# A change to a kernel

A Trainium2 kernel in Tile for eight cores. Each change is traced through the code before it is run; then its result is given, and at the end why.

## The inputs

From the reference program:

~~~python
kernel_name = 'mk_flamingo_gated_d1_seqx_r2_f8ad22'
~~~

The reference program's inputs, by name, type and shape, before any split over the cores:

~~~text
x: bfloat16 [2, 2048, 512]
ctx_1024: bfloat16 [2, 77, 512]
g_xattn: bfloat16 [1]
g_ffn: bfloat16 [1]
L0_xattn_Wq: bfloat16 [512, 512]
L0_xattn_bq: bfloat16 [512]
L0_xattn_Wk: bfloat16 [512, 512]
L0_xattn_bk: bfloat16 [512]
L0_xattn_Wv: bfloat16 [512, 512]
L0_xattn_bv: bfloat16 [512]
L0_ffn_router_gate: bfloat16 [512, 8]
L0_ffn_gate_w: bfloat16 [8, 512, 2048]
L0_ffn_up_w: bfloat16 [8, 512, 2048]
L0_ffn_down_w: bfloat16 [8, 2048, 512]
~~~

## The kernel

This version passes the check below.

~~~python
import math
import concourse.bass as bass
from concourse import mybir
from concourse.kernels.custom_comms.mesh import tile_mesh_alltoall_device
from concourse.replica_groups import get_cc_xor_peer_info
ACT = mybir.ActivationFunctionType
ALU = mybir.AluOpType
ET = mybir.EngineType
AX = mybir.AxisListType
BF = mybir.dt.bfloat16
F32 = mybir.dt.float32
I32 = mybir.dt.int32
U16 = mybir.dt.uint16
RG = [list(range(8))]
H = 512
NK = 4
NT = 4
NE = 8
CTX = 77
W = 64
CAP = 448
KEEP = 1280
XW = CAP + W
NI = 8
LG, CN, ON, MSG = 512, 528, 536, 544
E8 = ("core_a", "core_b", "hbm")
def input_shard_spec():
    return {
        "x": ("core_a", ("core_b", "hbm"), None),
        "ctx_1024": ("core_a", None, None),
    }
def kernel(tc, ins, outs):
    nc = tc.nc
    out = outs[0]
    vec, act, pool_e, pe = nc.vector, nc.scalar, nc.gpsimd, nc.tensor
    with (
        tc.sbuf_pool(name="const", bufs=1) as cp,
        tc.sbuf_pool(name="route", bufs=2) as rp,
        tc.psum_pool(name="ps", bufs=2) as psp,
    ):
        def psum(tag, dt=F32, cols=512):
            return psp.tile([128, cols], dt, name="ps_" + tag, tag=tag)
        xt = cp.tile([128, NT, H], BF, name="xt")
        gws = [cp.tile([128, NK, 1024], BF, name=f"gw{a}") for a in range(2)]
        uws = [cp.tile([128, NK, 1024], BF, name=f"uw{a}") for a in range(2)]
        dws = [cp.tile([128, NI, H], BF, name=f"dw{a}") for a in range(2)]
        x2 = cp.tile([128, NT, H], F32, name="x2")
        onehot = cp.tile([128, NT, NE * W], BF, name="onehot")
        lg = cp.tile([128, NT, NE], F32, name="lg")
        top = cp.tile([128, NT, NE], F32, name="top")
        mask = cp.tile([128, NT, NE], BF, name="mask")
        pT = cp.tile([128, NT, NK, 128], BF, name="pT")
        prT = cp.tile([128, NT, 128], BF, name="prT")
        co = cp.tile([128, NT], F32, name="co")
        vs = cp.tile([128, H], BF, name="vs")
        rt = cp.tile([128, 2, NK, NE], BF, name="rt")
        rs2 = cp.tile([128, NT], F32, name="rs2")
        ident = cp.tile([128, 128], BF, name="ident")
        ones = cp.tile([128, 128], BF, name="ones")
        before = cp.tile([128, 128], BF, name="before")
        slot = cp.tile([128, NE, W], BF, name="slot")
        lgall = cp.tile([128, NT, 8, NE], F32, name="lgall")
        cnq = cp.tile([128, NT * 8 * NE + 72], F32, name="cnq")
        nf = cp.tile([128, 1], F32, name="nf")
        flagi = cp.tile([128, 1], I32, name="flagi")
        mhalf = cp.tile([128, 1], F32, name="mhalf")
        ones_f = cp.tile([128, NE], F32, name="ones_f")
        sbufs = [cp.tile([128, CAP], BF, name=f"sil{j}") for j in range(3)]
        ubufs = [cp.tile([128, CAP], BF, name=f"upp{j}") for j in range(3)]
        ybufs = [cp.tile([128, NK, XW], BF, name=f"yT{j}") for j in range(2)]
        everys = [cp.tile([128, 8, H], BF, name=f"every{j}") for j in range(2)]
        xebufs = [cp.tile([128, NK, XW], BF, name=f"xe{j}") for j in range(4)]
        gv = ins["L0_ffn_gate_w"].rearrange("e (k p) i -> e p k i", p=128)
        uv = ins["L0_ffn_up_w"].rearrange("e (k p) i -> e p k i", p=128)
        dv = ins["L0_ffn_down_w"].rearrange("e (i p) h -> e p i h", p=128)
        pid = nc.sync.partition_id()
        pair2, half = pid & 6, pid & 1
        def load_expert(a):
            e = bass.ds(pair2 + a, 1)
            for q in range(2):
                s = slice(q * 512, (q + 1) * 512)
                c = bass.ds(half * 1024 + q * 512, 512)
                nc.sync.dma_start(out=gws[a][:, :, s], in_=gv[e, :, :, c])
                nc.sync.dma_start(out=uws[a][:, :, s], in_=uv[e, :, :, c])
            nc.sync.dma_start(out=dws[a][:], in_=dv[e, :, bass.ds(half * NI, NI), :])
        def rsqrt_var(st, rs):
            mv = rp.tile([128, 2], F32, name="mv")
            vec.bn_aggr(mv[:], st)
            ve = rp.tile([128, 1], F32, name="ve")
            vec.tensor_scalar(ve[:], mv[:, 1:2], 1e-5, None, op0=ALU.add)
            pool_e.tensor_tensor(rs, ve[:], mhalf[:], op=ALU.pow)
            return mv
        rcvs = {}
        def route(t, busy=True):
            ps = psum("a")
            pe.matmul(ps[:], prT[:CTX, t, :], vs[:CTX, :], start=True, stop=True)
            x2b = rp.tile([128, H], BF, name="x2b")
            if busy:
                vec.scalar_tensor_tensor(x2[:, t, :], ps[:], co[:, t:t + 1], xt[:, t, :], op0=ALU.mult, op1=ALU.add)
                act.copy(x2b[:], x2[:, t, :])
            else:
                vec.scalar_tensor_tensor(x2b[:], ps[:], co[:, t:t + 1], xt[:, t, :], op0=ALU.mult, op1=ALU.add)
                vec.scalar_tensor_tensor(x2[:, t, :], ps[:], co[:, t:t + 1], xt[:, t, :], op0=ALU.mult, op1=ALU.add)
            yield
            st = rp.tile([128, 6], F32, name="st")
            x2T = rp.tile([128, NK, 128], BF, name="x2T")
            if busy:
                vec.bn_stats(st[:], x2[:, t, :])
                yield
            ps = psum("a", BF)
            for k in range(NK):
                pe.transpose(ps[:, k * 128:(k + 1) * 128], x2b[:, k * 128:(k + 1) * 128], ident[:])
            act.copy(x2T[:].rearrange("p k c -> p (k c)"), ps[:])
            yield
            if not busy:
                vec.bn_stats(st[:], x2[:, t, :])
            mv = rsqrt_var(st[:], rs2[:, t:t + 1])
            if not busy:
                yield
            ps = psum("a")
            for m in range(2 * NK):
                pe.matmul(ps[:, 0:NE], x2T[:, m % NK, :], rt[:, m // NK, m % NK, :], start=(m == 0), stop=(m == 2 * NK - 1))
            vec.tensor_copy(lg[:, t, :], ps[:, 0:NE])
            vec.max(top[:, t, :], lg[:, t, :])
            vec.tensor_scalar(mask[:, t, :], lg[:, t, :], top[:, t, 1:2], None, op0=ALU.is_ge)
            yield
            ps = psum("a")
            pe.matmul(ps[:, 0:NE], before[:], mask[:, t, :], start=True, stop=True)
            pe.matmul(ps[:, NE:2 * NE], ones[:], mask[:, t, :], start=True, stop=True)
            pm = rp.tile([128, NE], BF, name="pm")
            vec.scalar_tensor_tensor(pm[:], mask[:, t, :], -128.0, ps[:, 0:NE], op0=ALU.mult, op1=ALU.add)
            snd = rp.tile([128, NE, MSG], BF, name="snd", bufs=1)
            sv = snd[:].rearrange("p (j h) m -> p j h m", h=2)
            act.copy(snd[:, :, CN:CN + NE], ps[:, None, NE:2 * NE].to_broadcast([128, NE, NE]))
            cnt2 = ps[:, NE:2 * NE].rearrange("p (a j) -> p j a", a=2)
            act.copy(sv[:, :, :, ON:ON + 2], cnt2[:, :, None, :].to_broadcast([128, NK, 2, 2]))
            yield
            oh = onehot[:, t, :].rearrange("p (e w) -> p e w", e=NE)
            vec.tensor_tensor(oh, slot[:], pm[:, :, None].to_broadcast([128, NE, W]), op=ALU.is_equal)
            yield
            xl2 = rp.tile([128, H], BF, name="xl2")
            vec.tensor_scalar(xl2[:], x2[:, t, :], mv[:, 0:1], rs2[:, t:t + 1], op0=ALU.subtract, op1=ALU.mult)
            lgm = snd[:, :, LG:LG + 2 * NE].bitcast(F32)
            vec.tensor_scalar(lgm, lg[:, t, None, :].to_broadcast([128, NE, NE]), rs2[:, t:t + 1], None, op0=ALU.mult)
            vec.memset(snd[:, :, ON + 2:MSG], 0.0)
            yield
            so = snd[:, :, 0:512].rearrange("p (j h) (a m) -> p j h a m", h=2, a=2)
            def double(k):
                s = slice(k * W, (k + 1) * W)
                vec.tensor_copy(so[:, :, 1, :, s], so[:, :, 0, :, s])
            for k in range(NK):
                ps = psum("a" if busy or k < 2 else "y")
                pe.matmul(ps[:], xl2[:, k * 128:(k + 1) * 128], onehot[:, t, :], start=True, stop=True)
                for a in range(2):
                    o = sv[:, :, 0, a * 256 + k * W:a * 256 + (k + 1) * W]
                    (vec.tensor_copy if a and not busy else act.copy)(o, ps[:, a * 256:(a + 1) * 256].rearrange("p (j w) -> p j w", j=NK))
                if k:
                    double(k - 1)
                yield
            double(NK - 1)
            rcv = rp.tile([128, NE, MSG], BF, name="rcv")
            tile_mesh_alltoall_device(tc, rcv[:].bitcast(U16), snd[:].bitcast(U16), replica_groups=RG)
            rcvs[t] = rcv
        def second_expert():
            r0 = rcvs[0]
            vec.tensor_copy(gws[1][0:1, 0, 0:1], r0[0:1, 0, 0:1])
            vec.tensor_copy(uws[1][0:1, 0, 0:1], r0[0:1, 0, 0:1])
            vec.tensor_copy(gws[1][0:1, 0, 512:513], r0[0:1, 0, 0:1])
            vec.tensor_copy(uws[1][0:1, 0, 512:513], r0[0:1, 0, 0:1])
            vec.tensor_copy(dws[1][0:1, 0, 0:1], r0[0:1, 0, 0:1])
            load_expert(1)
        def run(gen):
            for _ in gen:
                pass
        with (
            tc.sbuf_pool(name="prep", bufs=1) as pp, tc.sbuf_pool(name="front", bufs=2) as fp,
            tc.manual_schedule(engines={ET.PE, ET.Pool, ET.DVE, ET.Activation}),
        ):
            xv = ins["x"][0].rearrange("(t p) h -> p t h", p=128)
            ctx = pp.tile([128, H], BF, name="ctx")
            wk = pp.tile([128, NK, H], BF, name="wk")
            wq = pp.tile([128, NK, H], BF, name="wq")
            wv = pp.tile([128, NK, H], BF, name="wv")
            rows = pp.tile([1, 3 * H + 2], BF, name="rows")
            rtn = pp.tile([128, NK, NE], BF, name="rtn")
            nc.sync.dma_start(out=ctx[:CTX, :], in_=ins["ctx_1024"][0])
            nc.scalar.dma_start(out=rows[0:1, 0:H], in_=ins["L0_xattn_bq"][None, :])
            nc.sync.dma_start(out=wq[:], in_=ins["L0_xattn_Wq"].rearrange("(k p) h -> p k h", p=128))
            nc.scalar.dma_start(out=rows[0:1, H:2 * H], in_=ins["L0_xattn_bk"][None, :])
            nc.sync.dma_start(out=xt[:, 0, :], in_=xv[:, 0, :])
            nc.scalar.dma_start(out=rows[0:1, 2 * H:3 * H], in_=ins["L0_xattn_bv"][None, :])
            nc.sync.dma_start(out=wk[:], in_=ins["L0_xattn_Wk"].rearrange("(k p) h -> p k h", p=128))
            nc.sync.dma_start(out=xt[:, 1:NT, :], in_=xv[:, 1:NT, :])
            nc.sync.dma_start(out=wv[:], in_=ins["L0_xattn_Wv"].rearrange("(k p) h -> p k h", p=128))
            nc.sync.dma_start(out=rows[0:1, 3 * H:3 * H + 1], in_=ins["g_xattn"][None, :])
            nc.sync.dma_start(out=rows[0:1, 3 * H + 1:3 * H + 2], in_=ins["g_ffn"][None, :])
            nc.sync.dma_start(out=rtn[:], in_=ins["L0_ffn_router_gate"].rearrange("(k p) e -> p k e", p=128))
            load_expert(0)
            vec.memset(ident[:], 1.0)
            pool_e.affine_select(out=ident[:], in_=ident[:], pattern=[[-1, 128]], compare_op=ALU.is_equal, fill=0.0, base=0, channel_multiplier=1)
            vec.memset(ones[:], 1.0)
            pool_e.affine_select(out=before[:], in_=ones[:], pattern=[[1, 128]], compare_op=ALU.is_gt, fill=0.0, base=0, channel_multiplier=-1)
            vec.memset(mhalf[:], -0.5)
            vec.memset(ones_f[:], 1.0)
            for b in (*sbufs, *ubufs, *ybufs):
                vec.memset(b[:], 0.0)
            ps = psum("y")
            for _ in range(8):
                pe.matmul(ps[:, 0:CAP], ones[:], sbufs[0][:], start=True, stop=True)
            ps = psum("u")
            for m in range(2 * NK):
                pe.matmul(ps[:, m:m + 1], rows[0:1, m * 128:(m + 1) * 128], ones[0:1, 0:1], start=True, stop=True)
            bqB = pp.tile([128, NK, 128], BF, name="bqB")
            vec.tensor_copy(bqB[:], ps[:, 0:NK, None].to_broadcast([128, NK, 128]))
            bkT = pp.tile([128, NK], F32, name="bkT")
            vec.tensor_copy(bkT[:], ps[:, NK:2 * NK])
            ps = psum("g", BF)
            for k in range(NK):
                pe.transpose(ps[:, k * 128:k * 128 + CTX], ctx[:CTX, k * 128:(k + 1) * 128], ident[:CTX, :CTX])
            ctxT = pp.tile([128, NK, CTX], BF, name="ctxT")
            act.copy(ctxT[:], ps[:].rearrange("p (k c) -> p k c", k=NK)[:, :, :CTX])
            wqT = pp.tile([128, NK, H], BF, name="wqT")
            for ko in range(NK):
                ps = psum("y", BF)
                for ki in range(NK):
                    pe.transpose(ps[:, ki * 128:(ki + 1) * 128], wq[:, ki, ko * 128:(ko + 1) * 128], ident[:])
                act.copy(wqT[:, ko, :], ps[:])
            kT = pp.tile([128, NK, CTX], BF, name="kT")
            gT = pp.tile([128, NK, CTX], BF, name="gT")
            cx = cp.tile([128, 1], F32, name="cx")
            tg = cp.tile([128, 2], F32, name="tg")
            def attend(t0, n):
                ts = range(t0, t0 + n)
                mv = fp.tile([128, n, 2], F32, name=f"mv{t0}", bufs=1)
                for t in ts:
                    st = fp.tile([128, 6], F32, name=f"st{t}", bufs=1)
                    vec.bn_stats(st[:], xt[:, t, :])
                    vec.bn_aggr(mv[:, t - t0, :], st[:])
                rs = fp.tile([128, n], F32, name=f"rs{t0}", bufs=1)
                vec.tensor_scalar(rs[:], mv[:, :, 1], 1e-5, None, op0=ALU.add)
                pool_e.tensor_tensor(rs[:], rs[:], mhalf[:, 0:1].to_broadcast([128, n]), op=ALU.pow)
                if n > 1:
                    yield
                xT = fp.tile([128, n, NK, 128], BF, name=f"xT{t0}", bufs=1)
                xl = [fp.tile([128, H], BF, name=f"xln{t}", bufs=1) for t in ts]
                for t in ts:
                    i = t - t0
                    vec.tensor_scalar(xl[i][:], xt[:, t, :], mv[:, i, 0:1], rs[:, i:i + 1], op0=ALU.subtract, op1=ALU.mult)
                    yield
                    ps = psum("a", BF)
                    for k in range(NK):
                        pe.transpose(ps[:, k * 128:(k + 1) * 128], xl[i][:, k * 128:(k + 1) * 128], ident[:])
                    act.copy(xT[:, i].rearrange("p k c -> p (k c)"), ps[:])
                    yield
                ps = psum("u")
                for i in range(n):
                    o = ps[:, i * CTX:(i + 1) * CTX]
                    for k in range(NK):
                        pe.matmul(o, bqB[:, k, :], kT[:, k, :], start=(k == 0), stop=False)
                    for k in range(NK):
                        pe.matmul(o, xT[:, i, k, :], gT[:, k, :], start=False, stop=(k == NK - 1))
                sc = ps[:, 0:n * CTX].rearrange("p (i c) -> p i c", i=n)
                nm = fp.tile([128, n], F32, name=f"nm{t0}", bufs=1)
                vec.reduce_max(nm[:], sc, axis=AX.X, negate=True)
                pr = fp.tile([128, n, CTX], BF, name=f"pr{t0}", bufs=1)
                sm = fp.tile([128, n], F32, name=f"sm{t0}", bufs=1)
                for i in range(n):
                    act.activation(pr[:, i, :], sc[:, i, :], ACT.Exp, bias=nm[:, i:i + 1], accum_out=sm[:, i:i + 1])
                yield
                ps = psum("g", BF)
                for i in range(n):
                    pe.transpose(ps[:CTX, i * 128:(i + 1) * 128], pr[:, i, :], ident[:])
                act.copy(prT[:CTX, t0:t0 + n, :], ps[:CTX, 0:n * 128].rearrange("p (i c) -> p i c", i=n))
                vec.reciprocal(sm[:], sm[:])
                vec.tensor_scalar(co[:, t0:t0 + n], sm[:], cx[:, 0:1], None, op0=ALU.mult)
            at = [attend(0, 1), attend(1, 3)]
            ro = [route(0, False)]
            def a(t):
                next(at[t], None)
            def r(t):
                next(ro[t], None)
            a(0)
            pool_e.iota(slot[:], pattern=[[0, NE], [1, W]], base=-128, channel_multiplier=0, allow_small_or_imprecise_dtypes=True)
            ps = psum("g")
            for ko in range(NK):
                for ki in range(NK):
                    pe.matmul(ps[:, ko * CTX:(ko + 1) * CTX], wk[:, ki, ko * 128:(ko + 1) * 128], ctxT[:, ki, :], start=(ki == 0), stop=(ki == NK - 1))
            vec.tensor_tensor(kT[:], ps[:, 0:NK * CTX].rearrange("p (k c) -> p k c", k=NK), bkT[:, :, None].to_broadcast([128, NK, CTX]), op=ALU.add)
            a(0)
            ps = psum("g")
            for ki in range(NK):
                for ko in range(NK):
                    pe.matmul(ps[:, ki * CTX:(ki + 1) * CTX], wqT[:, ko, ki * 128:(ki + 1) * 128], kT[:, ko, :], start=(ko == 0), stop=(ko == NK - 1))
            act.copy(gT[:].rearrange("p k c -> p (k c)"), ps[:, :NK * CTX])
            a(1)
            a(0)
            ps = psum("g")
            pe.matmul(ps[:, 0:2], ones[0:1, :], rows[0:1, 3 * H:3 * H + 2], start=True, stop=True)
            for k in range(NK):
                pe.matmul(ps[:, NE:2 * NE], ones[:], rtn[:, k, :], start=(k == 0), stop=(k == NK - 1))
            act.activation(tg[:], ps[:, 0:2], ACT.Exp, scale=2.0)
            ps2 = psum("y")
            for k in range(NK):
                pe.matmul(ps2[:CTX, :], ctxT[:, k, :], wv[:, k, :], start=(k == 0), stop=False)
            pe.matmul(ps2[:CTX, :], ones[0:1, :CTX], rows[0:1, 2 * H:3 * H], start=False, stop=True)
            vec.tensor_scalar(tg[:], tg[:], 1.0, None, op0=ALU.add)
            vec.reciprocal(tg[:], tg[:])
            vec.tensor_scalar(tg[:], tg[:], -2.0, 1.0, op0=ALU.mult, op1=ALU.add)
            vec.tensor_scalar(cx[:], tg[:, 0:1], 1.0 / math.sqrt(float(H)), None, op0=ALU.mult)
            a(0)
            act.copy(vs[:CTX, :], ps2[:CTX, :])
            a(1)
            r(0)
            rm = pp.tile([128, NE], F32, name="rm")
            vec.tensor_scalar(rm[:], ps[:, NE:2 * NE], -1.0 / H, None, op0=ALU.mult)
            rc_ = pp.tile([128, NK, NE], F32, name="rc_")
            vec.tensor_tensor(rc_[:].rearrange("p k (a j) -> p k j a", a=2), rtn[:].rearrange("p k (j a) -> p k j a", a=2), rm[:, None, :].to_broadcast([128, NK, NE]).rearrange("p k (j a) -> p k j a", a=2), op=ALU.add)
            vec.tensor_copy(rt[:, 0], rc_[:])
            vec.tensor_tensor(rt[:, 1], rc_[:], rt[:, 0], op=ALU.subtract)
            r(0)
            r(0)
            a(1)
            r(0)
            a(1)
            r(0)
            r(0)
            r(0)
            a(1)
            for _ in range(5):
                r(0)
            for g_ in (*at, *ro):
                run(g_)
        with tc.sbuf_pool(name="ffn", bufs=2) as wp:
            gs = cp.tile([128, NT, NE], BF, name="gs")
            def exp_of_tanh(d, tmp):
                vec.tensor_scalar(tmp, d, -1.0, 1.0, op0=ALU.mult, op1=ALU.add)
                vec.reciprocal(tmp, tmp)
                vec.scalar_tensor_tensor(d, d, 1.0, tmp, op0=ALU.add, op1=ALU.mult)
            def gates(t0):
                ts, n = slice(t0, t0 + 2), 2
                ex = wp.tile([128, n, NE], F32, name="ex", bufs=1)
                vec.tensor_tensor(ex[:], lg[:, ts], top[:, ts, 0:1].to_broadcast([128, n, NE]), op=ALU.subtract)
                vec.tensor_tensor(ex[:], ex[:], rs2[:, ts, None].to_broadcast([128, n, NE]), op=ALU.mult)
                dn = wp.tile([128, n, NE], F32, name="dn", bufs=1)
                act.activation(ex[:], ex[:], ACT.Tanh, scale=0.5)
                yield
                exp_of_tanh(ex[:], dn[:])
                zs = wp.tile([128, n], F32, name="zs", bufs=1)
                vec.reduce_sum(zs[:], ex[:], axis=AX.X)
                gt = wp.tile([128, n, NE], F32, name="gt", bufs=1)
                vec.tensor_tensor(gt[:], ex[:], mask[:, ts], op=ALU.mult)
                s2 = wp.tile([128, n], F32, name="s2", bufs=1)
                vec.reduce_sum(s2[:], gt[:], axis=AX.X)
                den = wp.tile([128, n], F32, name="den", bufs=1)
                vec.scalar_tensor_tensor(den[:], zs[:], 1e-9, s2[:], op0=ALU.mult, op1=ALU.add)
                vec.reciprocal(den[:], den[:])
                vec.tensor_tensor(gt[:], gt[:], den[:, :, None].to_broadcast([128, n, NE]), op=ALU.mult)
                vec.tensor_scalar(gs[:, ts], gt[:], tg[:, 1:2], None, op0=ALU.mult)
            def combine_matrix(t):
                pg = wp.tile([128, NE, W], BF, name="pg")
                vec.tensor_tensor(pg[:], onehot[:, t, :].rearrange("p (e w) -> p e w", e=NE), gs[:, t, :, None].to_broadcast([128, NE, W]), op=ALU.mult)
                yield
                ps = psum("a", BF)
                pgf = pg[:].rearrange("p e w -> p (e w)")
                for j in range(NK):
                    pe.transpose(ps[:, j * 128:(j + 1) * 128], pgf[:, j * 128:(j + 1) * 128], ident[:])
                act.copy(pT[:, t].rearrange("p k c -> p (k c)"), ps[:])
            def limits():
                cn = cnq[:, 0:256].rearrange("p (t r e) -> p t r e", t=NT, r=8)
                ch = cnq[:, 256:288].rearrange("p (t e) -> p t e", t=NT)
                vec.reduce_sum(ch, cn.rearrange("p t r e -> p t e r"), axis=AX.X)
                vec.reduce_sum(cnq[:, 288:320].rearrange("p (t r) -> p t r", t=NT), cn, axis=AX.X)
                vec.reduce_sum(cnq[:, 320:328], ch.rearrange("p t e -> p e t"), axis=AX.X)
                yield
                vec.tensor_scalar(cnq[:, 256:288], cnq[:, 256:288], float(8 * W - CAP), None, op0=ALU.add)
                vec.tensor_scalar(cnq[:, 288:320], cnq[:, 288:320], float(NE * W - 256), None, op0=ALU.add)
                vec.tensor_scalar(cnq[:, 320:328], cnq[:, 320:328], float(32 * W - KEEP), None, op0=ALU.add)
                mx = wp.tile([128, 1], F32, name="mx", bufs=1)
                vec.reduce_max(mx[:], cnq[:, 0:328], axis=AX.X)
                vec.tensor_scalar(nf[:], mx[:], 0.0, None, op0=ALU.is_le)
                vec.tensor_scalar(flagi[:], mx[:], 0.0, None, op0=ALU.is_gt)
            def local_experts():
                pdv = nc.vector.partition_id()
                gd = nc.dram_tensor("gates_all", [NT, 8, NE, 128], F32)
                n = NT * 8
                with tc.sbuf_pool(name="local", bufs=1) as sp:
                    wide = [128, n, NE]
                    lx = sp.tile(wide, F32, name="lx")
                    vec.tensor_copy(lx[:].rearrange("p n (j a) -> p n j a", a=2), lgall[:].rearrange("p t r (a j) -> p (t r) j a", a=2))
                    first = sp.tile([128, NE], F32, name="first")
                    fi = sp.tile([128, NE], I32, name="fi")
                    pool_e.iota(fi[:], pattern=[[-1, NE]], base=NE, channel_multiplier=0)
                    vec.tensor_copy(first[:], fi[:])
                    rest = rp.tile([128, H], BF, name="x2b")[:].bitcast(F32).rearrange("p (n e) -> p n e", e=NE)
                    eq = rp.tile([128, NK, 128], BF, name="x2T")[:].rearrange("p k c -> p (k c)").bitcast(F32).rearrange("p (n e) -> p n e", e=NE)
                    sel = wp.tile([128, NE, W], BF, name="pg")[:].rearrange("p e w -> p (e w)").bitcast(F32).rearrange("p (n e) -> p n e", e=NE)
                    tops = [sp.tile([128, n], F32, name=f"top{j}") for j in range(2)]
                    mi = sp.tile([128, n], F32, name="mi")
                    src = lx[:]
                    for j in range(2):
                        vec.reduce_max(tops[j][:], src, axis=AX.X)
                        vec.tensor_tensor(eq, src, tops[j][:, :, None].to_broadcast(wide), op=ALU.is_equal)
                        vec.tensor_tensor(eq, eq, first[:, None, :].to_broadcast(wide), op=ALU.mult)
                        vec.reduce_max(mi[:], eq, axis=AX.X)
                        vec.tensor_tensor(eq, eq, mi[:, :, None].to_broadcast(wide), op=ALU.is_equal)
                        if j == 0:
                            vec.tensor_copy(sel, eq)
                            vec.scalar_tensor_tensor(rest, eq, -3e38, lx[:], op0=ALU.mult, op1=ALU.add)
                            src = rest
                        else:
                            vec.tensor_tensor(sel, sel, eq, op=ALU.add)
                    vec.tensor_tensor(lx[:], lx[:], tops[0][:, :, None].to_broadcast(wide), op=ALU.subtract)
                    act.activation(lx[:], lx[:], ACT.Tanh, scale=0.5)
                    exp_of_tanh(lx[:], rest)
                    z, den = (sp.tile([128, n], F32, name=q) for q in ("z", "den"))
                    vec.reduce_sum(z[:], lx[:], axis=AX.X)
                    vec.tensor_tensor(lx[:], lx[:], sel, op=ALU.mult)
                    vec.reduce_sum(den[:], lx[:], axis=AX.X)
                    vec.scalar_tensor_tensor(den[:], z[:], 1e-9, den[:], op0=ALU.mult, op1=ALU.add)
                    vec.reciprocal(den[:], den[:])
                    vec.tensor_tensor(lx[:], lx[:], den[:, :, None].to_broadcast(wide), op=ALU.mult)
                    idf = sp.tile([128, 128], F32, name="idf")
                    vec.tensor_copy(idf[:], ident[:])
                    lxf = lx[:].rearrange("p n e -> p (n e)")
                    gdf = gd[:, :, :, :].rearrange("t r e p -> (t r e) p")
                    for b in range(2):
                        ps = psum("a")
                        pe.transpose(ps[:, 0:128], lxf[:, b * 128:(b + 1) * 128], idf[:])
                        gt_ = sp.tile([128, 128], F32, name=f"gT{b}")
                        vec.tensor_copy(gt_[:], ps[:, 0:128])
                        nc.sync.dma_start(out=gdf[b * 128:(b + 1) * 128, :], in_=gt_[:])
                    own = sp.tile([128, NT, NE], F32, name="own")
                    vec.tensor_copy(own[:, :, None, :], lx[:].rearrange("p (t r) e -> p t r e", t=NT)[:, :, bass.ds(pdv, 1), :])
                    bi = sp.tile([128, NT, 8], I32, name="bi")
                    pool_e.iota(bi[:], pattern=[[128, NT], [512, 8]], base=0, channel_multiplier=1)
                    pos = sp.tile([128, NT], F32, name="pos")
                    vec.tensor_copy(pos[:, :, None], bi[:, :, bass.ds(pdv, 1)])
                    rel = sp.tile([128, NT, NT], F32, name="rel")
                    for c in range(NT):
                        vec.tensor_scalar(rel[:, c, :], pos[:], -128.0 * c, None, op0=ALU.add)
                    spare = rp.tile([128, NE, MSG], BF, name="snd", bufs=1)[:].rearrange("p e m -> p (e m)")[:, 0:2048]
                    def view(flat, dt):
                        return flat.bitcast(dt).rearrange("p (r c) -> p r c", r=8)
                    ii = view(spare, I32)
                    pool_e.iota(ii, pattern=[[512, 8], [1, 128]], base=0, channel_multiplier=0)
                    idx = view(xebufs[3][:].rearrange("p k c -> p (k c)"), F32)
                    vec.tensor_copy(idx, ii)
                    xT = xebufs[2][:].rearrange("p k (t c) -> p k t c", t=NT)
                    for t in range(NT):
                        st = rp.tile([128, 6], F32, name="st")
                        vec.bn_stats(st[:], x2[:, t, :])
                        mv = rp.tile([128, 2], F32, name="mv")
                        vec.bn_aggr(mv[:], st[:])
                        xl2 = rp.tile([128, H], BF, name="xl2")
                        vec.tensor_scalar(xl2[:], x2[:, t, :], mv[:, 0:1], rs2[:, t:t + 1], op0=ALU.subtract, op1=ALU.mult)
                        ps = psum("a", BF)
                        for k in range(NK):
                            pe.transpose(ps[:, k * 128:(k + 1) * 128], xl2[:, k * 128:(k + 1) * 128], ident[:])
                        vec.tensor_copy(xT[:, :, t, :], ps[:].rearrange("p (k c) -> p k c", k=NK))
                    rank, wg, part = (sp.tile([128, NT], F32, name=q) for q in ("rank", "wg", "part"))
                    gB = view(xt[:].rearrange("p t h -> p (t h)"), F32)
                    more = view(xebufs[0][:].rearrange("p k c -> p (k c)"), F32)
                    same = view(spare, F32)
                    gw_, uw_ = (rp.tile([128, NK, 128], BF, name="x2T") for _ in range(2))
                    dw_ = rp.tile([128, H], BF, name="x2b")
                    sl, hh = (wp.tile([128, H], BF, name="fin") for _ in range(2))
                    with tc.For_i(0, NE) as e:
                        vec.memset(rank[:], 0.0)
                        for c in range(NT):
                            nc.sync.dma_start(out=gB[:, :, None, :], in_=gd[c, :, bass.ds(e, 1), :][None].to_broadcast([128, 8, 1, 128]))
                            for t in range(NT):
                                g1 = own[:, t, bass.ds(e, 1)]
                                vec.tensor_scalar(more, gB, g1, None, op0=ALU.is_gt)
                                vec.tensor_scalar(same, idx, rel[:, c, t:t + 1], None, op0=ALU.is_lt)
                                vec.tensor_tensor(same, same, more, op=ALU.max)
                                vec.scalar_tensor_tensor(more, gB, g1, same, op0=ALU.is_ge, op1=ALU.mult)
                                vec.reduce_sum(part[:, t:t + 1], more, axis=AX.XY)
                            vec.tensor_tensor(rank[:], rank[:], part[:], op=ALU.add)
                        vec.tensor_scalar(rank[:], rank[:], float(KEEP), tg[:, 1:2], op0=ALU.is_lt, op1=ALU.mult)
                        vec.tensor_tensor(wg[:, :, None], rank[:, :, None], own[:, :, bass.ds(e, 1)], op=ALU.mult)
                        with tc.For_i(0, 2 * NI) as i:
                            nc.sync.dma_start(out=gw_[:], in_=gv[bass.ds(e, 1), :, :, bass.ds(i * 128, 128)])
                            nc.sync.dma_start(out=uw_[:], in_=uv[bass.ds(e, 1), :, :, bass.ds(i * 128, 128)])
                            nc.sync.dma_start(out=dw_[:], in_=dv[bass.ds(e, 1), :, bass.ds(i, 1), :])
                            g, u = psum("g"), psum("u")
                            for k in range(NK):
                                pe.matmul(g[:], gw_[:, k, :], xT[:, k].rearrange("p t c -> p (t c)"), start=(k == 0), stop=(k == NK - 1))
                            for k in range(NK):
                                pe.matmul(u[:], uw_[:, k, :], xT[:, k].rearrange("p t c -> p (t c)"), start=(k == 0), stop=(k == NK - 1))
                            act.activation(sl[:], g[:], ACT.Silu)
                            vec.tensor_tensor(hh[:], sl[:], u[:], op=ALU.mult)
                            for t in range(NT):
                                y = psum("a")
                                pe.matmul(y[:], hh[:, t * 128:(t + 1) * 128], dw_[:], start=True, stop=True)
                                vec.scalar_tensor_tensor(x2[:, t, :], y[:], wg[:, t:t + 1], x2[:, t, :], op0=ALU.mult, op1=ALU.add)
            offis = {}
            def arrived(t):
                vec.tensor_copy(lgall[:, t], rcvs[t][:, :, LG:LG + 2 * NE].bitcast(F32))
                vec.tensor_scalar(cnq[:, t * 64:(t + 1) * 64].rearrange("p (r e) -> p r e", r=8), rcvs[t][:, :, CN:CN + NE], -float(W), None, op0=ALU.add)
            def offsets(t):
                cnt = wp.tile([128, 2, NE], F32, name="cnt")
                vec.tensor_copy(cnt[:], rcvs[t][:, :, ON:ON + 2].rearrange("p r a -> p a r"))
                cum = wp.tile([128, 2, NE + 1], F32, name="cum")
                vec.memset(cum[:, :, 0:1], 0.0)
                for a in range(2):
                    vec.tensor_tensor_scan(cum[:, a, 1:NE + 1], ones_f[:], cnt[:, a, :], 0.0, op0=ALU.mult, op1=ALU.add)
                offi = wp.tile([128, 2, NE + 2], I32, name="offi")
                vec.tensor_scalar(offi[:, :, 0:NE], cum[:, :, 0:NE], float(CAP), None, op0=ALU.min)
                vec.tensor_scalar(offi[:, :, NE:NE + 1], cum[:, :, NE:NE + 1], float(CAP), 16.0, op0=ALU.min, op1=ALU.max)
                offis[t] = offi
            def load(t, a, lo, hi, eng, mn):
                return nc.values_load_multi_w_load_instructions(
                    offis[t][0:1, a, lo:hi], engines=[eng], min_val=mn, max_val=CAP,
                    skip_runtime_bounds_check_because="clamped by the instruction that writes it")[1]
            def compact(t):
                offs = [load(t, a, 0, NE, ET.DVE, 0) for a in range(2)]
                for r in range(NE):
                    for a in range(2):
                        vec.tensor_copy(xebufs[2 * (t % 2) + a][:, :, bass.ds(offs[a][r], W)], rcvs[t][:, r, a * 256:(a + 1) * 256].rearrange("p (k w) -> p k w", k=NK))
                    if r % 2:
                        yield
            backs = {}
            def expert(t, a, side):
                def at(step):
                    for f in side.get(step, ()):
                        f()
                xe, yT = xebufs[2 * (t % 2) + a], ybufs[a]
                reg = 2 * t + a
                (n_pe,) = load(t, a, NE, NE + 1, ET.PE, 16)
                pe.move_shape([pe.shape_register(reg)], [[(1, n_pe)]])
                (n_act,) = load(t, a, NE, NE + 1, ET.Activation, 16)
                act.move_shape([act.shape_register(reg)], [[(1, n_act)]])
                preg, areg = pe.shape_register(reg), act.shape_register(reg)
                def pd(ap):
                    return ap.shape_from_register(preg)
                def ad(ap):
                    return ap.shape_from_register(areg)
                hT = wp.tile([128, NI, CAP], BF, name="hT")
                for i in range(NI):
                    g, u = psum("g", F32, CAP), psum("u", F32, CAP)
                    for k in range(NK):
                        pe.matmul(pd(g[:, 0:CAP]), gws[a][:, k, i * 128:(i + 1) * 128], pd(xe[:, k, 0:CAP]), start=(k == 0), stop=(k == NK - 1))
                    for k in range(NK):
                        pe.matmul(pd(u[:, 0:CAP]), uws[a][:, k, i * 128:(i + 1) * 128], pd(xe[:, k, 0:CAP]), start=(k == 0), stop=(k == NK - 1))
                    s_, u_ = sbufs[i % 3], ubufs[i % 3]
                    act.activation(ad(s_[:]), ad(g[:, 0:CAP]), ACT.Silu)
                    act.activation(ad(u_[:]), ad(u[:, 0:CAP]), ACT.Copy)
                    at(i)
                    vec.tensor_tensor(hT[:, i, :], s_[:], u_[:], op=ALU.mult)
                for k in range(NK):
                    y = psum("y", F32, CAP)
                    for i in range(NI):
                        pe.matmul(pd(y[:, 0:CAP]), dws[a][:, i, k * 128:(k + 1) * 128], pd(hT[:, i, :]), start=(i == 0), stop=(i == NI - 1))
                    act.activation(ad(yT[:, k, 0:CAP]), ad(y[:, 0:CAP]), ACT.Copy)
                    at(NI + k)
            def give_back(t, a):
                yT = ybufs[a]
                ret = wp.tile([128, NE, 4 * W], BF, name="ret")
                offs = load(t, a, 0, NE, ET.DVE, 0)
                for r in range(NE):
                    vec.tensor_copy(ret[:, r, :].rearrange("p (k w) -> p k w", k=NK), yT[:, :, bass.ds(offs[r], W)])
                    if r == 3:
                        yield
                back = wp.tile([128, NE, 4 * W], BF, name="back")
                tile_mesh_alltoall_device(tc, back[:], ret[:], replica_groups=RG)
                backs[t, a] = back
            outv = out[:, :, :].rearrange("b s h -> (b s) h").rearrange("(r t p) h -> t p r h", r=8, t=NT)
            yws = {}
            def combine_half(t, a):
                bk = backs[t, a][:].rearrange("p (j h) (k w) -> p h k j w", h=2, k=NK)
                bv = wp.tile([128, NK, NK, W], BF, name="bv")
                for jp in range(2):
                    s = slice(2 * jp, 2 * jp + 2)
                    vec.tensor_tensor(bv[:, :, s, :], bk[:, 0, :, s, :], bk[:, 1, :, s, :], op=ALU.add)
                if a == 0:
                    yws[t] = wp.tile([128, NK, H], BF, name="yw", bufs=3)
                bvf = bv[:].rearrange("p k j w -> p k (j w)")
                yield
                for jp in range(2):
                    ps = psum("a", BF)
                    for k in range(NK):
                        pe.transpose(ps[:, k * 128:(k + 1) * 128], bvf[:, k, jp * 128:(jp + 1) * 128], ident[:])
                    act.copy(yws[t][:, 2 * a + jp, :], ps[:])
            def finish(t):
                ps = psum("a")
                for j in range(NK):
                    pe.matmul(ps[:], pT[:, t, j, :], yws[t][:, j, :], start=(j == 0), stop=(j == NK - 1))
                fin = wp.tile([128, H], BF, name="fin")
                vec.scalar_tensor_tensor(fin[:], ps[:], nf[:], x2[:, t, :], op0=ALU.mult, op1=ALU.add)
                every = everys[t % 2]
                with tc.collective(replica_groups=RG, shared_outs=[every[:]], sems=1, stream="gather") as cc:
                    for arm in tc.SwitchCoreId([ET.Pool], n=128):
                        rank = arm.logical % 8
                        to = get_cc_xor_peer_info(arm.logical, rank, node_id_4=arm.node_id_4)
                        cc.remote_dma(every[:, rank, :], fin[:], remote_sem=cc.sems[0], pid=to.peer_pid, routing_id=to.peer_routing_id, dma_engine_mask=to.peer_dma_mask)
                        if rank == 0:
                            inc = sum(bin(get_cc_xor_peer_info(arm.logical + r, r, node_id_4=arm.node_id_4).peer_dma_mask).count("1") for r in range(8))
                            cc.wait_inc(cc.sems[0], inc, acquire=[every[:]])
                nc.sync.dma_start(out=outv[t], in_=every[:])
            def stepper(gen):
                return lambda: next(gen, None)
            r1, r2, r3 = (stepper(route(t)) for t in range(1, NT))
            cms = [stepper(combine_matrix(t)) for t in range(NT)]
            with tc.manual_schedule(engines={ET.PE, ET.Pool, ET.DVE, ET.Activation}):
                arrived(0)
                offsets(0)
                run(compact(0))
                second_expert()
                for b in everys:
                    pool_e.memset(b[:], 0.0)
                last = None
                for u in range(2 * NT):
                    t, a = u // 2, u % 2
                    side = {}
                    def add(step, *fs):
                        side.setdefault(step, []).extend(fs)
                    def halves(step, tt, aa):
                        c = combine_half(tt, aa)
                        add(step, stepper(c))
                        add(step + 2, stepper(c))
                    if last is not None:
                        add(0, last)
                    if u < 3:
                        for s in range(12):
                            add(s, (r1, r2, r3)[u])
                    if a == 1 and t + 1 < NT:
                        add(6, lambda t=t: offsets(t + 1))
                        if t + 1 < NT - 1:
                            add(7, lambda t=t: arrived(t + 1))
                        c = compact(t + 1)
                        for s in range(8, 12):
                            add(s, stepper(c))
                    if u == 4 or u == 6:
                        t0 = u - 4
                        c = gates(t0)
                        add(5, stepper(c))
                        add(8, stepper(c))
                        for j in range(2):
                            add(9, cms[t0 + j])
                            add(11, cms[t0 + j])
                    if u == 3:
                        halves(0, 0, 0)
                        halves(3, 0, 1)
                    if u == 4:
                        halves(3, 1, 0)
                        add(0, lambda: arrived(3))
                        c = limits()
                        add(1, stepper(c))
                        add(2, stepper(c))
                    if u == 5:
                        halves(1, 1, 1)
                        add(4, lambda: finish(0))
                    if u == 6:
                        halves(1, 2, 0)
                        add(4, lambda: finish(1))
                    if u == 7:
                        halves(2, 2, 1)
                        add(5, lambda: finish(2))
                        halves(6, 3, 0)
                    expert(t, a, side)
                    if u == 4:
                        over = nc.values_load(flagi[0:1, 0:1], engines=[ET.PE, ET.Activation, ET.DVE, ET.SP, ET.Pool], min_val=0, max_val=1, skip_runtime_bounds_check_because="a comparison's result")
                        with tc.If(over > 0):
                            local_experts()
                    c = give_back(t, a)
                    next(c)
                    last = stepper(c)
                last()
                run(combine_half(NT - 1, 1))
                finish(NT - 1)
~~~

## The check

Each version is built for the chip and then run in the instruction-level simulator with its race detector on. The run must end, and the outputs must be finite and agree with the reference within bounds. A version can fail by a data race, a semaphore race, a deadlock, NaN or inf, wrong values, a read of memory that it has not written, or a refusal by the build. The simulator fills memory that was never written with NaN and refuses most reads of bytes that still belong to an earlier tile. Tile gives a tile its slot at its first write; tiles of one tag take their slots in the order in which the code first writes them, while other ready work may be reordered; a deadlock over slots is found when the kernel is built.

## Change 1, to the kernel above

~~~diff
--- before.py
+++ after.py
@@ -564,6 +564,56 @@
                 back = wp.tile([128, NE, 4 * W], BF, name="back")
                 tile_mesh_alltoall_device(tc, back[:], ret[:], replica_groups=RG)
                 backs[t, a] = back
+            LAST = NT - 1
+            pieces = {}
+            def give_back_piece(p):
+                ret = wp.tile([128, NE, 2 * W], BF, name=f"ret_{p}", bufs=1)
+                offs = load(LAST, 1, 0, NE, ET.DVE, 0)
+                for r in range(NE):
+                    vec.tensor_copy(ret[:, r, :].rearrange("p (k w) -> p k w", k=2), ybufs[1][:, 2 * p:2 * p + 2, bass.ds(offs[r], W)])
+                back = wp.tile([128, NE, 2 * W], BF, name=f"back_{p}", bufs=1)
+                tile_mesh_alltoall_device(tc, back[:], ret[:], replica_groups=RG)
+                pieces[p] = back
+            def combine_piece(p):
+                bk = pieces[p][:].rearrange("p (j h) (k w) -> p h k j w", h=2, k=2)
+                bv = wp.tile([128, 2, NK, W], BF, name=f"bv_{p}", bufs=1)
+                vec.tensor_tensor(bv[:], bk[:, 0], bk[:, 1], op=ALU.add)
+                bvf = bv[:].rearrange("p k j w -> p k (j w)")
+                for jp in range(2):
+                    ps = psum("a", BF)
+                    for k in range(2):
+                        pe.transpose(ps[:, k * 128:(k + 1) * 128], bvf[:, k, jp * 128:(jp + 1) * 128], ident[:])
+                    (vec.tensor_copy if jp else act.copy)(yws[LAST][:, 2 + jp, p * 256:(p + 1) * 256], ps[:, 0:256])
+            def finish_last():
+                every = everys[LAST % 2]
+                accs = [psum(q) for q in ("g", "u")]
+                fins = [wp.tile([128, 256], BF, name=f"fin_{p}", bufs=1) for p in range(2)]
+                def sums(p, js):
+                    for j in js:
+                        pe.matmul(accs[p][:, 0:256], pT[:, LAST, j, :], yws[LAST][:, j, p * 256:(p + 1) * 256], start=(j == 0), stop=(j == NK - 1))
+                for p in range(2):
+                    sums(p, (0, 1))
+                for p in range(2):
+                    combine_piece(p)
+                    sums(p, (2, 3))
+                    vec.scalar_tensor_tensor(fins[p][:], accs[p][:, 0:256], nf[:], x2[:, LAST, p * 256:(p + 1) * 256], op0=ALU.mult, op1=ALU.add)
+                with tc.collective(replica_groups=RG, shared_outs=[every[:]], sems=2, stream="gather") as cc:
+                    for arm in tc.SwitchCoreId([ET.Pool], n=128):
+                        rank, to, inc = route_to_0(arm)
+                        for p in range(2):
+                            cc.remote_dma(every[:, rank, p * 256:(p + 1) * 256], fins[p][:], remote_sem=cc.sems[p], pid=to.peer_pid, routing_id=to.peer_routing_id, dma_engine_mask=to.peer_dma_mask)
+                        if rank == 0:
+                            for p in range(2):
+                                cc.wait_inc(cc.sems[p], inc, acquire=[every[:, :, p * 256:(p + 1) * 256]])
+                for p in range(2):
+                    s = slice(p * 256, (p + 1) * 256)
+                    nc.sync.dma_start(out=outv[LAST, :, :, s], in_=every[:, :, s])
+            def route_to_0(arm):
+                rank = arm.logical % 8
+                to = get_cc_xor_peer_info(arm.logical, rank, node_id_4=arm.node_id_4)
+                first = arm.logical - rank
+                inc = sum(bin(get_cc_xor_peer_info(first + r, r, node_id_4=arm.node_id_4).peer_dma_mask).count("1") for r in range(8))
+                return rank, to, inc
             outv = out[:, :, :].rearrange("b s h -> (b s) h").rearrange("(r t p) h -> t p r h", r=8, t=NT)
             yws = {}
             def combine_half(t, a):
@@ -590,11 +640,9 @@
                 every = everys[t % 2]
                 with tc.collective(replica_groups=RG, shared_outs=[every[:]], sems=1, stream="gather") as cc:
                     for arm in tc.SwitchCoreId([ET.Pool], n=128):
-                        rank = arm.logical % 8
-                        to = get_cc_xor_peer_info(arm.logical, rank, node_id_4=arm.node_id_4)
+                        rank, to, inc = route_to_0(arm)
                         cc.remote_dma(every[:, rank, :], fin[:], remote_sem=cc.sems[0], pid=to.peer_pid, routing_id=to.peer_routing_id, dma_engine_mask=to.peer_dma_mask)
                         if rank == 0:
-                            inc = sum(bin(get_cc_xor_peer_info(arm.logical + r, r, node_id_4=arm.node_id_4).peer_dma_mask).count("1") for r in range(8))
                             cc.wait_inc(cc.sems[0], inc, acquire=[every[:]])
                 nc.sync.dma_start(out=outv[t], in_=every[:])
             def stepper(gen):
@@ -657,14 +705,15 @@
                         halves(2, 2, 1)
                         add(5, lambda: finish(2))
                         halves(6, 3, 0)
+                        add(9, lambda: give_back_piece(0))
                     expert(t, a, side)
                     if u == 4:
                         over = nc.values_load(flagi[0:1, 0:1], engines=[ET.PE, ET.Activation, ET.DVE, ET.SP, ET.Pool], min_val=0, max_val=1, skip_runtime_bounds_check_because="a comparison's result")
                         with tc.If(over > 0):
                             local_experts()
-                    c = give_back(t, a)
-                    next(c)
-                    last = stepper(c)
-                last()
-                run(combine_half(NT - 1, 1))
-                finish(NT - 1)
+                    if u < 2 * NT - 1:
+                        c = give_back(t, a)
+                        next(c)
+                        last = stepper(c)
+                give_back_piece(1)
+                finish_last()
~~~

### Trace

1. The diff, hunk by hunk.
 - Hunk 1 adds `give_back_piece`, `combine_piece`, `finish_last` and `route_to_0`. In pool `ffn` it adds the one-slot tags `ret_0/1`, `back_0/1`, `bv_0/1`, `fin_0/1`. It uses PSUM tags `a`, `g`, `u`, and a collective on stream `gather` with two semaphores.
 - Hunk 2 makes `finish` take `rank, to, inc` from `route_to_0(arm)`.
 - Hunk 3 adds `give_back_piece(0)` at step 9 of unit 7, skips `give_back` for u = 7, and replaces the tail by `give_back_piece(1)` and `finish_last()`.

2. Names and closures. `finish_last` uses `outv`, `yws` and `route_to_0`, all bound later in the same function but before the call at the tail. `stepper`, `load` and `ybufs` exist at call time. This closes.

3. The removed `last()`. For u = 6 `last = stepper(c)` still runs, and unit 7 opens with `add(0, last)`, so `give_back(3, 0)` completes and `backs[3, 0]` is set at step 0. `halves(6, 3, 0)` then runs at steps 6 and 8 and creates `yws[3]`. For u = 7 no second half is left pending, since no generator was made. This closes.

4. Is `ybufs[1]` ready at step 9? `at(NI + k)` follows the copy of `yT[:, k, 0:CAP]`, so step 9 is k = 1, and chunks 0 and 1 are written. Piece 0 reads `2 * p:2 * p + 2` = 0:2. Piece 1 reads 2:4 after `expert` has returned, with k = 2 and 3 done. The offset is at most 448, so 448 + 64 = 512 = XW stays in bounds. Columns past the register-held length were zeroed by `vec.memset(b[:], 0.0)` or hold an older finite result. This closes.

5. Index agreement of the pieces. `ret` is [128, 8, 128] with (k w), k = 2. `back` splits as `(j h) (k w)`, so `bk[:, 0]` is [128, 2, 4, 64], equal to `bv`. For p = 1, jp = 1, k = 1 the transpose takes columns 128:256 of (j w) and lands at PSUM columns 128:256, which go to `yws[3][:, 3, 256:512]`. The old form put chunk k = 3 at columns 384:512 of the same row, and the new one does too. Both halves of the row are covered, by p = 0 and p = 1. This closes.

6. PSUM. `accs` take one slot each of `g` and `u`; the transposes use `a`. Do the transposes between `sums(p, (0, 1))` and `sums(p, (2, 3))` break the open accumulation? The Trainium skill's PSUM page says a first matmul, or a narrow transpose, clears the bits of its own 2 KiB bank only. `accs[0]`, `accs[1]` and the `a` tiles are in different banks, so both open groups keep their bits. Each has start at j = 0 and stop at j = 3. Tag `a` needs two slots per piece, released by `act.copy` and `vec.tensor_copy`. VectorE's `scalar_tensor_tensor` has one PSUM tensor input, which is legal. This closes.

7. The gather. Per arm two remote copies go out, `every[:, rank, 0:256]` on `cc.sems[0]` and `256:512` on `cc.sems[1]`. Rank 0 waits on each for `inc`. For rank 0, `first = arm.logical - rank` equals `arm.logical`, so the sum is the old one. Each semaphore gets one copy from each of eight cores, matching eight masks. Both `fins` are written before the block. The rule for mixing `sems=1` and `sems=2` on one stream is left out, as is the body of the all-to-all; no finding is drawn from either.

8. Space. Growth per partition: `ret_` 8·128·2 = 2048, `back_` 2048, `bv_` 2·4·64·2 = 1024, `fin_` 512; 5632 each, times two = 11264 bytes. Old tags `ret`, `back`, `bv` and `fin` keep their two slots, being used by earlier units. Does this fit?

9. Pool `const`, rounded to 32 bytes:
 - xt 4096, gws 16384, uws 16384, dws 16384: 53248.
 - x2 8192, onehot 4096, lg/top/mask 320, pT 4096, prT 1024: 70976.
 - co 32, vs 1024, rt 128, rs2 32, three 128-wide matrices 768, slot 1024, lgall 1024, cnq 1312: 76320.
 - nf, flagi, mhalf, ones_f 128; sbufs and ubufs 5376; ybufs 8192; everys 16384; xebufs 16384: 122784.
 - cx, tg, gs 128: 122912.

10. Pool `route`: mv 64, ve 64, st 64, pm 64, x2b 2048, x2T 2048, xl2 2048, snd 8704 (one slot), rcv 17408. Sum 32512; running total 155424.

11. Pool `ffn` before the change: small gate tiles and mx 320, pg 2048, cnt 128, cum 192, offi 192, hT 14336, ret 8192, back 8192, bv 4096, yw 12288, fin 2048. Sum 52032; running total 207456. Pools `prep` and `front` are closed by then.

12. Pool `local`, opened inside `ffn`: lx 1024, first and fi 64, top0/1 256, mi 128, z and den 256, idf 512, gT0/1 1024, own 128, bi 128, pos 32, rel 64, rank/wg/part 96. Sum 3712; peak before the change 211168.

13. The Trainium skill's SBUF page gives 224 KiB active per partition less 16 KiB of DMA descriptor scratch, about 208 KiB = 212992 bytes. The passing version fits with 1824 bytes to spare, which agrees with `local_experts` borrowing slots of `x2b`, `x2T`, `pg`, `snd`, `xt` and `xebufs`.

14. After the change `ffn` is 63296. Const, route and ffn alone make 218720, which is 5728 above 212992; with `local` the peak is 222432, 9440 above. Could the new tiles reuse freed bytes? Each has its own tag through `name=f"ret_{p}"` and the like, with `bufs=1`, and without `offset=` slots are shared only within a tag. Pool `local` ending earlier does not help, since the sum without it is already over. Only a limit near the full 224 KiB would admit it, and the Pool queue's descriptor scratch takes the difference.

15. Weighing. Indices, accumulation groups, arrival counts and ordering of the split tail all close. The eight new one-slot tags do not: 11264 bytes were added where 1824 remained. That fault is met when pools are laid out, on every schedule, ahead of any run. The forecast is a refusal at build for lack of SBUF space; the remaining doubt is the exact limit the builder applies.

Verdict before the run: the build refuses it (chance of passing: 18 in 100).

### Result

The version was refused by the build.

~~~text
ValueError: Not enough space for pool "ffn" with 61.8125 kb per partition, max_allocated=0 in MemoryType.SB. There was 56.0625 kb per partition left
Pool allocated at kernel.py:372
~~~

## Trying a fix

Steps 8, 14 and 15 found this. Pool "ffn" asks 61.8125 kb (63296 bytes), of which 11264 are the eight `bufs=1` tags; 56.0625 kb (57408) were left. The pieces must reuse the idle two-slot tags `ret`, `back`, `bv` and `fin`, which also leaves room for `local`.

~~~diff
--- before.py
+++ after.py
@@ -568,14 +568,14 @@
             pieces = {}
             def give_back_piece(p):
-                ret = wp.tile([128, NE, 2 * W], BF, name=f"ret_{p}", bufs=1)
+                ret = wp.tile([128, NE, 2 * W], BF, name="ret")
                 offs = load(LAST, 1, 0, NE, ET.DVE, 0)
                 for r in range(NE):
                     vec.tensor_copy(ret[:, r, :].rearrange("p (k w) -> p k w", k=2), ybufs[1][:, 2 * p:2 * p + 2, bass.ds(offs[r], W)])
-                back = wp.tile([128, NE, 2 * W], BF, name=f"back_{p}", bufs=1)
+                back = wp.tile([128, NE, 2 * W], BF, name="back")
                 tile_mesh_alltoall_device(tc, back[:], ret[:], replica_groups=RG)
                 pieces[p] = back
             def combine_piece(p):
                 bk = pieces[p][:].rearrange("p (j h) (k w) -> p h k j w", h=2, k=2)
-                bv = wp.tile([128, 2, NK, W], BF, name=f"bv_{p}", bufs=1)
+                bv = wp.tile([128, 2, NK, W], BF, name="bv")
                 vec.tensor_tensor(bv[:], bk[:, 0], bk[:, 1], op=ALU.add)
                 bvf = bv[:].rearrange("p k j w -> p k (j w)")
@@ -588,5 +588,5 @@
                 every = everys[LAST % 2]
                 accs = [psum(q) for q in ("g", "u")]
-                fins = [wp.tile([128, 256], BF, name=f"fin_{p}", bufs=1) for p in range(2)]
+                fins = [wp.tile([128, 256], BF, name="fin") for _ in range(2)]
                 def sums(p, js):
                     for j in js:
~~~

Pool ffn returns to 52032 bytes, leaving 5376 for the 3712 of local. Each tag has two slots for two pieces. The earlier returns are consumed by step 8 of unit 7, before piece 0 at step 9, and finish(1) and finish(2) precede both fins, so no slot cycle is expected. What remains is the two-semaphore gather on a stream that elsewhere has one, and the narrower all-to-all, which the space fault may have hidden. Chance of passing: 77 in 100.

The patched version passed the check.

The run confirms the space repair and that no later fault was hidden for this check; the patched version was not run on a chip. It cures the fault, and the split tail stays whole. It gives up separate storage: the pieces wait for slots of earlier `ret`, `back`, `bv` and `fin` tiles, and `fins` for the sends of `finish(1)` and `finish(2)`. Larger tiles of the same tags, used in part, would also do. The "must" before the run is too strict for `fin`: `fin_0` and `fin_1` together take 1024 bytes, which fit in the 1664 that are left once `local` is counted.

## Why change 1 failed

A pool reserves `bufs` slots for every tag, each the size of that tag's largest tile, whether or not the tiles are live together. This is the tile pools' own rule, applied to the room left by the pools still open. Before the change the `ffn` pool fitted because every unit's return went through the same two-slot tags, and a half-size tile under those tags adds nothing.

On a chip. The build refuses this version, so no program exists and nothing reaches a chip.

The trace in hindsight. The forecast was right. Steps 8, 11 and 14 decided it.

Step 13 is false in "1824 bytes to spare": the room that the builder reports, less `ffn` before the change and `local`, leaves 1664. Step 14's "5728 above" and "9440 above" are right against 212992, but against the builder's room the values are 5888 and 9600. Step 15 repeats "1824 remained". The trace's sums for const and route recount to 155424, so the builder's room ends 160 bytes below 208 KiB; what accounts for those bytes is not printed.

The result settles step 15's doubt about the builder's limit. Step 7 is false in "Rank 0 waits on each": `cc.wait_inc` by default only declares the count, and the later DMAs that read `every` wait for it; the refusal does not turn on this. Step 7 left open the mixing of `sems=1` and `sems=2` and the all-to-all's body. The patched version keeps both as the change wrote them and passes the check.

To carry over. When a change brings new tile names into a pool while memory is nearly full, add slots times padded bytes for every new tag to the pool's size, and compare the sum with what the other open pools leave. Do the same for any pool opened inside it. Check whether existing tags of the same pool could hold the pieces.
